# A change to a kernel

A Trainium2 kernel in raw Bass. Each change is traced through the code before it is run; then its result is given, and at the end why.

## The inputs

From the reference program:

~~~python
kernel_name = 'mk_decoder_postln_d1_seqx_r4_4ad5f7'
~~~

The reference program's inputs, by name, type and shape:

~~~text
x: float32 [16, 256, 256]
ctx_1024: float32 [16, 77, 256]
mask_BxSxS2_if1: int32 [16, 256, 77]
L0_attn_Wq: float32 [256, 1024]
L0_attn_Wk: float32 [256, 1024]
L0_attn_Wv: float32 [256, 1024]
L0_attn_Wo: float32 [1024, 256]
L0_attn_Wa: float32 [256, 16]
L0_attn_ba: float32 [16]
L0_xattn_Wq: float32 [256, 256]
L0_xattn_bq: float32 [256]
L0_xattn_Wk: float32 [256, 256]
L0_xattn_bk: float32 [256]
L0_xattn_Wv: float32 [256, 256]
L0_xattn_bv: float32 [256]
L0_xattn_Wo: float32 [256, 256]
L0_xattn_bo: float32 [256]
L0_ffn_router_w: float32 [8, 256]
L0_ffn_gate_w: float32 [8, 256, 512]
L0_ffn_gate_b: float32 [8, 512]
L0_ffn_up_w: float32 [8, 256, 512]
L0_ffn_up_b: float32 [8, 512]
L0_ffn_down_w: float32 [8, 512, 256]
L0_ffn_down_b: float32 [8, 256]
~~~

## The kernel

This version passes the check below. Parts that the changes do not touch are left out, as marked.

~~~python
from contextlib import ExitStack
import concourse.bass as bass
from concourse import mybir
F32 = mybir.dt.float32
F32R = mybir.dt.float32r
BF16 = mybir.dt.bfloat16
I32 = mybir.dt.int32
U32 = mybir.dt.uint32
ALU = mybir.AluOpType
ACT = mybir.ActivationFunctionType
AX = mybir.AxisListType
P = 128
LN_EPS = 1e-5
META = 4
class Shapes:
    def __init__(self, x, wq, ctx, gate_w):
        self.counted = []
        self.B, self.N, self.D = x.shape
        self.NB = self.N // P
        self.KC = self.D // P
        self.H = 16
        self.DH = wq.shape[1] // self.H
        self.PAIRS = self.H // 2
        self.S2 = ctx.shape[1]
        self.E, _, self.FF = gate_w.shape
    def semaphore(self, nc, name):
        self.counted.append(nc.alloc_semaphore(name))
# ... lines 28 to 32 left out
class CrossInputs:
# ... lines 34 to 39 left out
        def sb(name, shape, dt=F32):
            return ctx.enter_context(nc.sbuf_tensor(name, shape, dt))
# ... lines 42 to 62 left out
    def turn(self, pe, n, bank):
# ... lines 64 to 73 left out
        else:
            for k in range(KC):
                for half in range(2):
                    j = 2 * (n - 5) + half
                    rows, first = self.block_rows(j), (2 * k + half) * P
                    mm = pe.transpose(bank[:, first:first + rows], self.ctx_rows[0:rows, j, k * P:(k + 1) * P],
                                      ident[0:rows, 0:rows])
        return mm
    def keep(self, act, n, bank):
# ... lines 83 to 87 left out
        first = 2 * (n - 5) * P
        rows = P + self.block_rows(2 * (n - 5) + 1)
        return act.copy(self.ctxT[:, :, first:first + rows], bank.rearrange("p (k n) -> p k n", k=KC)[:, :, 0:rows])
    def load(self, sp, part):
        ctx_in, mask, wq, bq, wk, bk, wv, bv, wo, bo, router_w = self.sources
        KC, D, FULL, LEFT, loaded = self.KC, self.D, self.FULL, self.LEFT, self.loaded
        STRIPS = P // 32
        if part == 0:
            for rows, b_in in ((self.bv_rows, bv), (self.bo_rows, bo)):
                sp.dma_start(rows[:], b_in.rearrange("(a n) -> a n", a=1).to_broadcast([P, D])).then_inc(self.bias_loaded, 16)
            for n, w in enumerate((wq, wk, wv)):
                sp.dma_start(self.w_raw[n][:], w.rearrange("(k p) n -> p k n", p=P)).then_inc(loaded, 16)
            return
        if part == 1:
            ctx_flat = ctx_in.rearrange("b s d -> (b s) d")
            sp.dma_start(self.ctx_rows[:, 0:FULL, :], ctx_flat[0:FULL * P, :].rearrange("(j p) d -> p j d", p=P)).then_inc(loaded, 16)
            sp.dma_start(self.ctx_rows[0:LEFT, FULL, :], ctx_flat[FULL * P:self.ROWS, :]).then_inc(loaded, 16)
            sp.dma_start(self.mask_in[:], mask.rearrange("b (k p) s -> b p k s", p=P)[0]).then_inc(self.mask_loaded, 16)
            return
        wo_slots = self.w_raw[3][:].rearrange("p k (r t x) -> p k r t x", r=STRIPS, t=KC)
        wo_heads = wo.rearrange("(k p) (t r x) -> p k r t x", p=P, t=KC, r=STRIPS)
        for t in range(KC):
            for k in range(KC):
                sp.dma_start(wo_slots[:, k, :, t, :], wo_heads[:, k, :, t, :]).then_inc(loaded, 16)
        sp.dma_start(self.rw_rows[:], router_w).then_inc(loaded, 16)
        for col, b_in in ((self.bq_col, bq), (self.bk_col, bk)):
            sp.dma_start(col[:], b_in.rearrange("(k p) -> p k", p=P), allow_slow_non_contiguous=True).then_inc(loaded, 16)
def linear_attention(nc, sh, cross, x, wq, wk, wv, wo, wa, ba, x1_dram, x1_bo_dram):
    B, N, D, H, DH, NB, KC, PAIRS = sh.B, sh.N, sh.D, sh.H, sh.DH, sh.NB, sh.KC, sh.PAIRS
    PW = H * DH
    HALF = PW // 2
    HEADS_HALF = HALF // DH
# ... lines 120 to 125 stand in the diff
            return ctx.enter_context(nc.sbuf_tensor(name, shape, dt))
        def ps(name, shape, dt=F32):
            return ctx.enter_context(nc.psum_tensor(name, shape, dt))
        def sem(name):
            return sh.semaphore(nc, name)
        w_raw = [sb(f"a_w_raw{n}", [P, KC, PW]) for n in range(2)]
        w_hi = [sb(f"a_w_hi{n}", [P, KC, PW], F32R) for n in range(3)]
        w_lo = [sb(f"a_w_lo{n}", [P, KC, PW], F32R) for n in range(3)]
        wo_hi, wo_lo = sb("a_wo_hi", [P, PAIRS, D], F32R), sb("a_wo_lo", [P, PAIRS, D], F32R)
        wa_raw = sb("a_wa_raw", [P, KC, H])
# ... lines 136 to 142 stand in the diff
        cT = sb("a_cT", [H, N])
        c_col = [sb(f"a_c_col{n}", [P, NB, H]) for n in range(2)]
        c_rows = [sb(f"a_c_rows{n}", [P, 2, N]) for n in range(ROWS_AHEAD)]
        c_dram = nc.dram_tensor("a_c_scratch", [B, H, N], F32).ap()
        qk_exp, qk_relu = sb("a_qk_exp", [P, 2, N]), sb("a_qk_relu", [P, 2, N])
        qk = [sb(f"a_qk{g}", [P, 2, N]) for g in range(PAIRS)]
# ... lines 149 to 155 stand in the diff
        stats, mv = sb("a_stats", [P, NB, 6]), sb("a_mv", [P, NB, 2])
        ln_var, rstd = sb("a_ln_var", [P, NB]), sb("a_rstd", [P, NB])
        eps_col, den_eps = sb("a_eps_col", [P, 1]), sb("a_den_eps", [P, 1])
        x1, x1_bo = sb("a_x1", [P, NB, D]), sb("a_x1_bo", [P, NB, D])
        ps_mix = ps("a_ps_mix", [P, 512])
        ps_qk = ps("a_ps_qk", [P, 2, N])
        ps_zc = ps("a_ps_zc", [P, 512])
        ps_s = [ps(f"a_ps_s{h}", [P, 512]) for h in range(2)]
        ps_o = [ps(f"a_ps_o{n}", [P, 2, N]) for n in range(2)]
        ps_y = ps("a_ps_y", [P, NB, D])
        c_view = ps_zc[:, N:N + NB * H].rearrange("p (b h) -> p b h", b=NB)
        zT_view = ps_zc[0:H, 0:N]
        ident_ready, consts_ready = sem("a_ident_ready"), sem("a_consts_ready")
        consts_step = sem("a_consts_step")
        raw_loaded = [sem(f"a_raw_loaded{n}") for n in range(4)]
        small_loaded = sem("a_small_loaded")
        w_hi_done, w_lo_done = sem("a_w_hi_done"), sem("a_w_lo_done")
        wa_hi_done, wa_lo_done = sem("a_wa_hi_done"), sem("a_wa_lo_done")
        x_in_loaded, x_res_loaded, x1_stored = sem("a_x_in_loaded"), sem("a_x_res_loaded"), cross.x1_stored
        cross_turned, cross_kept, halves_step = sem("a_cross_turned"), sem("a_cross_kept"), sem("a_halves_step")
        pool_turns, vec_turns = sem("a_pool_turns"), sem("a_vec_turns")
        xT_made, x_hi_done, x_lo_done = sem("a_xT_made"), sem("a_x_hi_done"), sem("a_x_lo_done")
# ... lines 178 to 183 stand in the diff
        s_made = sem("a_s_made")
        decay_exp = [sem(f"a_decay_exp{h}") for h in range(2)]
        decay_masked = [sem(f"a_decay_masked{h}") for h in range(2)]
        probs_done = [sem(f"a_probs_done{h}") for h in range(2)]
        keys_summed, o_made, ln_done, rden_done = (
            sem("a_keys_summed"), sem("a_o_made"), sem("a_ln_done"), sem("a_rden_done"))
        oT_done, oT_hi_done, oT_lo_done, y_added = (
            sem("a_oT_done"), sem("a_oT_hi_done"), sem("a_oT_lo_done"), sem("a_y_added"))
        resid_done, ln_step, var_ready, rstd_step, x1_ready, x1_bo_ready = (
            sem("a_resid_done"), sem("a_ln_step"), sem("a_var_ready"), sem("a_rstd_step"), sem("a_x1_ready"), sem("a_x1_bo_ready"))
        block = ctx.enter_context(nc.Block())
        x_rows = x.rearrange("b (k p) d -> b p k d", p=P)
        x1_rows = x1_dram.rearrange("b (k p) d -> b p k d", p=P)
        x1_bo_rows = x1_bo_dram.rearrange("b (k p) d -> b p k d", p=P)
        def raw_view(n):
            return w_raw[n % 2][:] if n < 3 else w_raw[n % 2][:].rearrange("p k (g n) -> p (k g) n", n=D)
        w_parts = [(w_hi[n], w_lo[n]) for n in range(3)] + [(wo_hi, wo_lo)]
        flat_qk = ps_qk[:].rearrange("p a n -> p (a n)")
        flat_o = [t[:].rearrange("p a n -> p (a n)") for t in ps_o]
        banks = [ps_mix[:], flat_qk, ps_zc[:], ps_s[0][:], ps_s[1][:], flat_o[0], flat_o[1]]
        EARLY_TURNS = 4
        def has(b, ahead):
            return not isinstance(b, int) or 0 <= b + ahead < B
        def all_sequences(eng, sequence):
            for b in range(B):
                sequence(b, b % 2)
        def back(b, par, g, steps):
            return (b, par, g - steps) if g >= steps else (b - 1, 1 - par, g - steps + PAIRS)
        def projected_before(b, g):
            return (b + 1, g - 1) if g else (b, PAIRS - 1)
        def exists(b, g, steps):
            return g >= steps or has(b, -1)
        @block.sync
        def _(sp):
            sp.dma_start(x_in[:], x_rows[0]).then_inc(x_in_loaded, 16)
            sp.dma_start(wa_raw[:], wa.rearrange("(k p) h -> p k h", p=P)).then_inc(small_loaded, 16)
            sp.dma_start(ba_col[:], ba.rearrange("(h a) -> h a", a=1)).then_inc(small_loaded, 16)
            for n, w in enumerate((wq, wk, wv, wo)):
                if n >= 2:
                    sp.wait_ge(w_lo_done, n - 1)
                sp.dma_start(raw_view(n), w.rearrange("(k p) n -> p k n", p=P)).then_inc(raw_loaded[n], 16)
            def load_x(b):
                sp.wait_ge(xT_made, b)
                sp.dma_start(x_in[:], x_rows[b]).then_inc(x_in_loaded, 16)
            def load_residual(b):
                sp.wait_ge(resid_done, b)
                sp.dma_start(x_res[:], x_rows[b]).then_inc(x_res_loaded, 16)
            def store_x1(b):
                sp.wait_ge(x1_ready, b + 1)
                sp.dma_start(x1_rows[b], x1[:]).then_inc(x1_stored, 16)
                sp.wait_ge(x1_bo_ready, b + 1)
                sp.dma_start(x1_bo_rows[b], x1_bo[:]).then_inc(x1_stored, 16)
# ... lines 236 to 243 stand in the diff
                    sp.wait_ge(decay_exp[1], n - ROWS_AHEAD + 1)
                two_rows = c_dram[b, 2 * g:2 * g + 2, :].rearrange("(a h) n -> a (h n)", a=1)
                sp.dma_start(c_rows[n % ROWS_AHEAD][:].rearrange("p h n -> p (h n)"), two_rows.to_broadcast([P, 2 * N]))\
# ... lines 247 to 266 stand in the diff
                        sp.wait_ge(x1_stored, 32)
                        sp.dma_start(cross.x_first[:], x1_rows[0]).then_inc(cross.first_loaded, 16)
# ... lines 269 to 276 stand in the diff
        @block.gpsimd
        def _(pool):
            pool.memset(ident[:], 0.0).then_inc(consts_step, 1)
            pool.wait_ge(consts_step, 1)
            pool.affine_select(out=ident[:], in_=ident[:], compare_op=ALU.not_equal, fill=1.0, base=0,
                               pattern=[[-1, P]], channel_multiplier=1).then_inc(ident_ready, 1)
            pool.memset(ones[:], 1.0).then_inc(consts_step, 1)
            pool.memset(scan_ones[:], 1.0).then_inc(consts_step, 1)
            pool.memset(eps_col[:], LN_EPS).then_inc(consts_step, 1)
            pool.wait_ge(consts_step, 4)
            pool.memset(den_eps[:], EPS).then_inc(consts_ready, 1)
            def mask_decay(b, g):
                for h in range(2):
                    pool.wait_ge(decay_exp[h], b * PAIRS + g + 1)
                    pool.sem_inc(pool_turns, 1)
                    d = decay[h][:, :].rearrange("p (t i) -> p t i", i=P)[:, 0:3:2, :]
                    pool.affine_select(out=d, in_=d, compare_op=ALU.is_ge, fill=0.0, base=0,
                                       pattern=[[0, 2], [1, P]], channel_multiplier=-1)\
                        .then_inc(decay_masked[h], 1)
            def sum_keys(b, g):
                for h in range(2):
                    pool.wait_ge(probs_done[h], b * PAIRS + g + 1)
                pool.sem_inc(pool_turns, 1)
                pool.tensor_tensor(key_sum[:], probs[:, :, P:N], probs[:, :, N:TRI], ALU.add).then_inc(keys_summed, 1)
            def low_oT(b, g):
                pool.wait_ge(oT_hi_done, b * PAIRS + g + 1)
                pool.sem_inc(pool_turns, 1)
# ... lines 304 to 323 left out
        def _(act):
# ... lines 325 to 331 left out
            def exp_qk(b, g):
                act.wait_ge(qk_made, b * PAIRS + g + 1)
                act.wait_ge(qk_done, b * PAIRS + g)
                act.activation(qk_exp[:], ps_qk[:], ACT.Exp)
                act.activation(qk_relu[:], ps_qk[:], ACT.Relu).then_inc(qk_kept, 1)
            def log_decay(b):
                act.wait_ge(z_kept, b + 1)
                act.activation(z_exp[:], z_sb[:], ACT.Exp, scale=-1.0).then_inc(z_exp_done, 1)
                act.wait_ge(z_exp_done, b + 1)
                act.wait_ge(c_summed, b)
                act.activation(decT[:], z_exp[:], ACT.Ln, bias=1.0).then_inc(dec_done, 1)
            def keep_v(b, par, half, blk):
                act.wait_ge(v_made, b * VU + half * NB + blk + 1)
                if not isinstance(b, int) or b >= 2:
                    act.wait_ge(o_made, (b - 1) * PAIRS)
                act.copy(values[par][:, blk, half * HEADS_HALF:(half + 1) * HEADS_HALF, :],
                         ps_mix[:].rearrange("p (h d) -> p h d", d=DH)).then_inc(v_done, 1)
            def exp_decay(b, par, g):
                n = b * PAIRS + g
                rows, c_now = c_rows[n % ROWS_AHEAD], c_col[par]
                act.wait_ge(c_kept, b + 1)
                act.wait_ge(rows_loaded[n % ROWS_AHEAD], 16 * (n // ROWS_AHEAD + 1))
                for h in range(2):
                    act.wait_ge(probs_done[h], n)
                    head = 2 * g + h
                    act.activation(decay[h][:, 0:N], rows[:, h, :], ACT.Exp,
                                   bias=c_now[:, 0, head:head + 1], scale=-1.0)
                    act.activation(decay[h][:, N:TRI], rows[:, h, P:N], ACT.Exp,
                                   bias=c_now[:, 1, head:head + 1], scale=-1.0).then_inc(decay_exp[h], 1)
# ... lines 361 to 371 stand in the diff
                    act.wait_ge(y_added, b * PAIRS + g - 1)
                act.copy(oT_hi[g % 2][:], oT[g % 2][:]).then_inc(oT_hi_done, 1)
            def root(b):
                act.wait_ge(var_ready, b + 1)
                act.activation(ln_var[:], mv[:, :, 1], ACT.Ln, bias=eps_col[:]).then_inc(rstd_step, 1)
                act.wait_ge(rstd_step, 2 * b + 1)
                act.activation(rstd[:], ln_var[:], ACT.Exp, scale=-0.5).then_inc(rstd_step, 1)
            def sequence(b, par):
                for g in range(PAIRS):
                    exp_decay(b, par, g)
                    if g == 2 and has(b, 1):
                        log_decay(b + 1)
                    if g == 3 and has(b, -1):
                        root(b - 1)
                    if has(b, 1):
                        if g in (1, 2):
                            keep_v(b + 1, 1 - par, g - 1, 0)
                    if exists(b, g, 2):
                        before, _, pair = back(b, par, g, 2)
                        high_oT(before, pair)
                    if exists(b, g, 1):
                        before, _, pair = back(b, par, g, 1)
                        invert_den(before, pair)
                    if has(b, 1):
                        exp_qk(b + 1, g)
                        if g in (1, 2):
                            keep_v(b + 1, 1 - par, g - 1, 1)
# ... lines 399 to 428 left out
        def _(vec):
# ... lines 430 to 435 left out
                vec.tensor_tensor(xT_lo[:], ps_mix[:].rearrange("p (k n) -> p k n", k=KC), xT_hi[:].bitcast(F32),
                                  ALU.subtract).then_inc(x_lo_done, 1)
            def keep_z(b):
                vec.wait_ge(z_made, b + 1)
                vec.tensor_scalar(z_sb[:], zT_view, ba_shift[:, 0:1], Z_FLOOR, ALU.add, ALU.max).then_inc(z_kept, 1)
            def sum_decay(b):
                vec.wait_ge(dec_done, b + 1)
                vec.wait_ge(c_turned, b)
                vec.wait_ge(c_stored, 16 * b)
                vec.tensor_tensor_scan(cT[:], scan_ones[:], decT[:], 0.0, ALU.mult, ALU.add).then_inc(c_summed, 1)
            def keep_c(b, par):
                vec.wait_ge(c_turned, b + 1)
                if b >= 2:
                    vec.wait_ge(decay_exp[1], (b - 1) * PAIRS)
                vec.tensor_copy(c_col[par][:], c_view).then_inc(c_kept, 1)
            def finish_qk(b, g):
                vec.wait_ge(qk_kept, b * PAIRS + g + 1)
                if not isinstance(b, int) or b:
                    vec.wait_ge(s_made, (b - 1) * PAIRS + g + 1)
                vec.scalar_tensor_tensor(qk[g][:], qk_exp[:], 1.0, qk_relu[:], ALU.min, ALU.add).then_inc(qk_done, 1)
            def weigh(b, g):
                vec.wait_ge(s_made, b * PAIRS + g + 1)
                vec.wait_ge(o_made, b * PAIRS + g)
                for h in range(2):
                    vec.wait_ge(decay_masked[h], b * PAIRS + g + 1)
                    vec.tensor_tensor(probs[:, h, :], ps_s[h][:, 0:TRI], decay[h][:], ALU.mult)\
# ... lines 462 to 468 stand in the diff
            def add_residual(b):
                vec.wait_ge(y_added, (b + 1) * PAIRS)
                vec.wait_ge(x_res_loaded, 16 * (b + 1))
                vec.wait_ge(x1_ready, b)
                vec.tensor_tensor(resid[:], ps_y[:], x_res[:], ALU.add).then_inc(resid_done, 1)
                vec.wait_ge(resid_done, b + 1)
                for blk in range(NB):
                    vec.bn_stats(stats[:, blk, :], resid[:, blk, :]).then_inc(ln_step, 1)
                vec.wait_ge(ln_step, NB * b + NB)
                vec.sem_inc(vec_turns, 1)
                for blk in range(NB):
                    last = vec.bn_aggr(mv[:, blk, :], stats[:, blk, :])
                last.then_inc(var_ready, 1)
            def scale_x1(b):
                vec.wait_ge(rstd_step, 2 * b + 2)
                vec.wait_ge(x1_stored, 32 * b)
                for blk in range(NB):
                    last = vec.tensor_scalar(x1[:, blk, :], resid[:, blk, :], mv[:, blk, 0:1], rstd[:, blk:blk + 1],
                                             ALU.subtract, ALU.mult)
                last.then_inc(x1_ready, 1)
                vec.wait_ge(x1_ready, b + 1)
                if isinstance(b, int) and b == 0:
                    vec.wait_ge(cross.bias_loaded, 32)
                vec.tensor_tensor(x1_bo[:], x1[:], cross.bo_rows[:].unsqueeze(1).to_broadcast([P, NB, D]), ALU.add)\
                    .then_inc(x1_bo_ready, 1)
            def sequence(b, par):
                for g in range(PAIRS):
                    if g == 1 and has(b, 1):
                        keep_z(b + 1)
                    if g == 4 and has(b, 1):
# ... lines 499 to 509 stand in the diff
                    if g == 4 and has(b, -1):
                        scale_x1(b - 1)
                if has(b, 2):
                    x_lo(b + 2)
            low_weights(0)
            vec.wait_ge(wa_hi_done, 1)
            vec.tensor_tensor(wa_lo[:], wa_raw[:], wa_hi[:].bitcast(F32), ALU.subtract).then_inc(wa_lo_done, 1)
            vec.tensor_scalar(ba_shift[:], ba_col[:], DECAY_SHIFT, None, ALU.add).then_inc(wa_lo_done, 1)
            low_weights(1)
            x_lo(0)
            keep_z(0)
            vec.wait_ge(consts_ready, 1)
            for g in range(PAIRS - 1):
                finish_qk(0, g)
                if g in (0, 1):
                    low_weights(2 + g)
                if g == 2:
                    sum_decay(0)
                if g == 5:
                    keep_c(0, 0)
            x_lo(1)
            all_sequences(vec, sequence)
            normalise(B - 1, PAIRS - 2)
            normalise(B - 1, PAIRS - 1)
            add_residual(B - 1)
            scale_x1(B - 1)
# ... lines 536 to 543 left out
        def _(pe):
# ... lines 545 to 550 left out
            def turn_x(b):
                pe.wait_ge(x_in_loaded, 16 * (b + 1))
                pe.wait_ge(v_done, VU * b)
                for k in range(KC):
                    for blk in range(NB):
                        mm = pe.transpose(ps_mix[:, k * N + blk * P:k * N + (blk + 1) * P],
# ... lines 557 to 572 left out
            def turn_c(b):
                pe.wait_ge(c_summed, b + 1)
                for blk in range(NB):
                    mm = pe.transpose(c_view[:, blk, :], cT[:, blk * P:(blk + 1) * P], ident[0:H, 0:H])
                mm.then_inc(c_turned, 1)
            def project_v(b, half, blk):
                if (half, blk) == (0, 0):
                    pe.wait_ge(x_lo_done, b + 1)
                pe.wait_ge(v_done, VU * b + half * NB + blk)
                rows, cols = slice(blk * P, (blk + 1) * P), slice(half * HALF, (half + 1) * HALF)
                split_product(ps_mix[:], [
                    ((xT_hi[:, k, rows], xT_lo[:, k, rows]), (w_hi[2][:, k, cols], w_lo[2][:, k, cols]))
                    for k in range(KC)]).then_inc(v_made, 1)
            def score(b, g):
                pe.wait_ge(qk_done, b * PAIRS + g + 1)
                for h in range(2):
                    pe.wait_ge(probs_done[h], b * PAIRS + g)
                for out, j, i in ((slice(0, N), slice(0, P), slice(0, N)), (slice(N, TRI), slice(P, N), slice(P, N))):
                    for h in range(2):
                        rows = slice(h * DH, (h + 1) * DH)
                        mm = pe.matmul(ps_s[h][:, out], qk[g][rows, 1, j], qk[g][rows, 0, i], start=True, stop=True)
                mm.then_inc(s_made, 1)
            def weighted_values(b, par, g):
                n = b * PAIRS + g
                pe.wait_ge(v_done, VU * (b + 1))
                if exists(b, g, 2):
                    pe.wait_ge(oT_done, n - 1)
                for h in range(2):
                    pe.wait_ge(probs_done[h], n + 1)
                out = [ps_o[g % 2][h * DH:(h + 1) * DH, :, :] for h in range(2)]
                for j, keys, cols in ((0, slice(0, N), slice(0, N)), (1, slice(N, TRI), slice(P, N))):
# ... lines 604 to 614 stand in the diff
                    pe.wait_ge(resid_done, b)
                pe.wait_ge(oT_lo_done, b * PAIRS + g + 1)
                for blk in range(NB):
                    rows = slice(blk * P, (blk + 1) * P)
                    for n, (l, r) in enumerate(((oT_hi[g % 2], wo_hi), (oT_hi[g % 2], wo_lo), (oT_lo[g % 2], wo_hi))):
                        mm = pe.matmul(ps_y[:, blk, :], l[:, rows], r[:, g, :], start=(g == 0 and blk == 0 and n == 0),
                                       stop=(g == PAIRS - 1 and n == 2), skip_group_check=True)
                mm.then_inc(y_added, 1)
            def sequence(b, par):
                for g in range(PAIRS):
                    score(b, g)
                    if has(b, 1) and g in (1, 2):
                        project_v(b + 1, g - 1, 0)
                    if exists(b, g, 1):
                        weighted_values(*back(b, par, g, 1))
                    if exists(b, g, 3):
                        before, _, pair = back(b, par, g, 3)
                        add_y(before, pair)
                    if has(b, 1):
                        project_qk(b + 1, g)
                        if g == 0:
                            project_z(b + 1)
                        if g in (1, 2):
                            project_v(b + 1, g - 1, 1)
                        if g == 5:
                            turn_c(b + 1)
                if has(b, 2):
# ... lines 642 to 671 left out
def cross_attention(nc, sh, cross, x1_dram, x1_bo_dram, mask, x2_dram, sum_dram, logits_all):
    B, N, D, H, NB, KC, S2, E = sh.B, sh.N, sh.D, sh.H, sh.NB, sh.KC, sh.S2, sh.E
    DK = D // H
# ... lines 675 to 678 left out
    PAD = 80
    HH = H // 2
# ... lines 681 to 683 left out
    CHUNKS = H * PAD // P
# ... lines 685 to 689 left out
    with ExitStack() as ctx:
        def sb(name, shape, dt=F32):
            return ctx.enter_context(nc.sbuf_tensor(name, shape, dt))
        def ps(name, shape, dt=F32):
            return ctx.enter_context(nc.psum_tensor(name, shape, dt))
        def sem(name):
            return sh.semaphore(nc, name)
# ... lines 697 to 707 left out
        xT, qT = sb("b_xT", [P, KC, N]), sb("b_qT", [P, KC, N])
        probs = [[sb(f"b_probs{n}_{blk}", [P, H, PAD]) for blk in range(NB)] for n in range(2)]
        top, den, rden = ([[sb(f"b_{x}{n}_{blk}", [P, H]) for blk in range(NB)] for n in range(2)]
                          for x in ("top", "den", "rden"))
        pT = [sb(f"b_pT{n}", [P, CHUNKS, N]) for n in range(2)]
        oT = sb("b_oT", [P, 2, N])
# ... lines 714 to 717 left out
        x2, x2T = sb("b_x2", [P, NB, D]), sb("b_x2T", [P, KC, N])
# ... lines 719 to 722 left out
        ps_m = ps("b_ps_m", [P, 2, N])
        ps_o = ps("b_ps_o", [P, 2, N])
        ps_lg = ps_m[:, 0, 0:NB * E].rearrange("p (n e) -> p n e", n=NB)
        mask_loaded = cross.mask_loaded
        k_banks = [t[:].rearrange("p a n -> p (a n)") for t in (ps_o, ps_m)]
# ... lines 728 to 741 left out
        exp_done, den_done, rden_done, p_normed = sem("b_exp_done"), sem("b_den_done"), sem("b_rden_done"), sem("b_p_normed")
# ... lines 743 to 749 left out
        x2_rows = x2_dram[0:B * N, 0:D].rearrange("(b k p) d -> b p k d", b=B, p=P)
        sum_rows = sum_dram[0:B * N, :].rearrange("(b k p) d -> b p k d", b=B, p=P)
# ... lines 752 to 762 left out
        def has(b, ahead):
            return not isinstance(b, int) or 0 <= b + ahead < B
# ... lines 765 to 773 left out
        def _(sp):
            def load_x(b):
                if not isinstance(b, int) or b > 1:
                    sp.wait_ge(xT_made, b)
                sp.dma_start(x_in[:], x1_rows[b]).then_inc(x_in_loaded, 16)
# ... lines 779 to 803 left out
            load_x(1)
# ... lines 805 to 809 left out
            for n in range(B * N, x2_dram.shape[0], P):
# ... lines 811 to 817 left out
            load_x(2)
# ... lines 819 to 822 left out
            def sequence(b, par, turn):
                if has(b, 2) and has(b, -1):
                    load_k(b + 2, par)
                    load_x(b + 2)
# ... lines 827 to 836 left out
            sp.wait_ge(spare_stored, 32 * ((x2_dram.shape[0] - B * N) // P))
            sp.wait_ge(x2_stored, 32 * B)
        @block.gpsimd
        def _(pool):
# ... lines 841 to 846 left out
            def over_keys(cols):
                return cols[:].unsqueeze(2).to_broadcast([P, H, S2])
            def shift(b, par, blk):
                pool.wait_ge(top_done, unit(b, blk) + 1)
                p = probs[par][blk][:, :, 0:S2]
                pool.tensor_tensor(p, p, over_keys(top[par][blk]), ALU.subtract).then_inc(shifted, 1)
            def weigh(b, par, blk):
                pool.wait_ge(rden_done, unit(b, blk) + 1)
                p = probs[par][blk][:, :, 0:S2]
                pool.tensor_tensor(p, p, over_keys(rden[par][blk]), ALU.mult).then_inc(p_normed, 1)
# ... lines 857 to 865 left out
            for blk in range(NB):
                pool.memset(probs[0][blk][:], 0.0).then_inc(probs_cleared, 1)
# ... lines 868 to 873 left out
            for blk in range(NB):
                pool.memset(probs[1][blk][:], 0.0).then_inc(probs_cleared, 1)
# ... lines 876 to 878 left out
        def _(act):
            def keep_k(n):
# ... lines 881 to 883 left out
                for side in range(HT):
                    ins = act.activation(k_all[:, t, c * SEQS:(c + 1) * SEQS, side, :], k_cols, ACT.Identity,
                                         bias=bk_masked[:, side, t:t + 1], scale=pair_mask[:, side:side + 1])
# ... lines 887 to 892 left out
            def keep_q(b):
# ... lines 894 to 896 left out
                for t in range(KC):
                    ins = act.activation(qT[:, t, :], ps_m[:, t, :], ACT.Identity, bias=bq_col[:, t:t + 1])
                ins.then_inc(q_kept, 1)
            def exponentials(b, par, blk):
                act.wait_ge(shifted, unit(b, blk) + 1)
                p = probs[par][blk][:, :, 0:S2]
                act.activation(p, p, ACT.Exp).then_inc(exp_done, 1)
# ... lines 904 to 912 left out
            def keep_oT(b):
# ... lines 914 to 916 left out
                act.copy(oT[:], ps_o[:]).then_inc(oT_kept, 1)
            def normalise(b):
                act.wait_ge(var_ready, b + 1)
                act.activation(ln_var[:], mv[:, :, 1], ACT.Ln, bias=eps_col[:]).then_inc(rstd_step, 1)
                act.wait_ge(rstd_step, 4 * b + 1)
                act.activation(rstd[:], ln_var[:], ACT.Exp, scale=-0.5).then_inc(rstd_step, 1)
                act.wait_ge(rstd_step, 4 * b + 2)
                act.activation(minus_rstd[:], rstd[:], ACT.Copy, scale=-1.0).then_inc(rstd_step, 1)
                act.wait_ge(rstd_step, 4 * b + 3)
                for blk in range(NB):
                    ins = act.activation(shift[:, blk:blk + 1], mv[:, blk, 0:1], ACT.Copy, scale=minus_rstd[:, blk:blk + 1])
# ... lines 928 to 932 left out
                for blk in range(NB):
                    ins = act.activation(x2[:, blk, :], resid[:, blk, :], ACT.Identity, bias=shift[:, blk:blk + 1],
                                         scale=rstd[:, blk:blk + 1])
# ... lines 936 to 988 left out
        def _(vec):
# ... lines 990 to 1008 left out
            def keep_scores(b, par, blk):
# ... lines 1010 to 1016 left out
                for r in range(TILES):
                    ins = vec.scalar_tensor_tensor(
                        probs[par][blk][:, SLOTS * r:SLOTS * (r + 1), 0:S2],
# ... lines 1020 to 1023 left out
                vec.tensor_reduce(top[par][blk][:], probs[par][blk][:, :, 0:S2], AX.X, ALU.max).then_inc(top_done, 1)
            def sums(b, par, blk):
                n = unit(b, blk)
                vec.wait_ge(exp_done, n + 1)
                vec.tensor_reduce(den[par][blk][:], probs[par][blk][:, :, 0:S2], AX.X, ALU.add).then_inc(den_done, 1)
                vec.wait_ge(den_done, n + 1)
                vec.reciprocal(rden[par][blk][:], den[par][blk][:]).then_inc(rden_done, 1)
            def add_residual(b):
# ... lines 1032 to 1035 left out
                vec.tensor_tensor(resid[:], ps_o[:], x_bo[:], ALU.add).then_inc(y_kept, 1)
# ... lines 1037 to 1075 left out
        def _(pe):
# ... lines 1077 to 1139 left out
            def turn_probs(b, par, blk, groups):
# ... lines 1141 to 1144 left out
                flat = probs[par][blk][:].rearrange("p h k -> p (h k)")
# ... lines 1146 to 1152 left out
            def weigh_values(b, par, turn):
# ... lines 1154 to 1157 left out
                for t in range(2):
                    if t:
                        pe.wait_ge(pT_kept, NG * unit(b, NB))
                    for i in range(3):
                        for side in range(2):
                            mm = pe.matmul(ps_o[side * VC:(side + 1) * VC, t, :], v_now[par][:, t, 3 * side + i, :],
                                           pT[par][:, 5 * t + 2 * side + i, :], start=(i == 0), stop=(i == 2))
                mm.then_inc(o_made, 1)
            def project_o(b):
                pe.wait_ge(oT_kept, b + 1)
                for blk in range(NB):
                    for t in range(2):
                        mm = pe.matmul(ps_o[:, blk, :], oT[:, t, blk * P:(blk + 1) * P], woT[:, t, :], start=(t == 0), stop=(t == 1))
# ... lines 1171 to 1234 left out
class Plan:
    def __init__(self, sh):
        self.T, self.HALF = 512, 256
        self.SHIFT = self.T.bit_length() - 1
        self.TOKENS = sh.B * sh.N
# ... lines 1240 to 1266 left out
def route_tokens(nc, sh, plan, logits, slot_col, slot_row, counts, x2_dram, expert_of, tile_table):
    E, D = sh.E, sh.D
    NBK, T, HALF, BIGS, TILES = plan.BLOCKS, plan.T, plan.HALF, plan.BIGS, plan.TILES
    with ExitStack() as ctx:
        def sb(name, shape, dt=F32):
            return ctx.enter_context(nc.sbuf_tensor(name, shape, dt))
        def sem(name):
            return sh.semaphore(nc, name)
        shifted, probs, rest = sb("r_shifted", [P, NBK, E]), sb("r_probs", [P, NBK, E]), sb("r_rest", [P, NBK, E])
# ... lines 1276 to 1280 left out
        order = sb("r_order", [P, E])
# ... lines 1282 to 1285 left out
        before, ones = sb("r_before", [P, P], BF16), sb("r_ones", [P, P], BF16)
# ... lines 1287 to 1313 left out
        def _(pool):
# ... lines 1315 to 1320 left out
            pool.memset(ones[:], 1.0).then_inc(consts_step, 1)
# ... lines 1322 to 1327 left out
            pool.affine_select(out=before[:], in_=ones[:], compare_op=ALU.is_gt, fill=0.0, base=0,
                               pattern=[[1, P]], channel_multiplier=-1).then_inc(consts_ready, 1)
        @block.scalar
        def _(act):
# ... lines 1332 to 1335 left out
            act.activation(probs[:], shifted[:], ACT.Exp).then_inc(exp_done, 1)
# ... lines 1337 to 1341 left out
        def _(pe):
# ... lines 1343 to 1345 left out
            pe.matmul(ps_rank[:, 1, :], ones[:], by_expert, start=True, stop=True).then_inc(ranked, 1)
            pe.matmul(ps_rank[:, 0, :], before[:], by_expert, start=True, stop=True).then_inc(ranked, 1)
        @block.vector
        def _(vec):
# ... lines 1350 to 1361 left out
            link(vec.tensor_reduce(col[:], probs[:], AX.X, ALU.add))
            link(vec.reciprocal(rcol[:], col[:]))
            link(vec.tensor_tensor(probs[:], probs[:], over(rcol[:]), ALU.mult))
            vec.wait_ge(floats_ready, 2)
            for k, pool_of in ((0, probs), (1, rest)):
# ... lines 1367 to 1371 left out
                if k == 0:
                    vec.tensor_scalar(meta[:, :, 2], col[:], -1.0, float(E), ALU.mult, ALU.add)
                    link(vec.scalar_tensor_tensor(rest[:], picked[:, 0, :, :], -2.0, probs[:], ALU.mult, ALU.add))
# ... lines 1375 to 1433 left out
def run_experts(nc, sh, plan, ident, x2_dram, slot_col, slot_row, counts, expert_of, tile_table, gate_w, gate_b, up_w, up_b, down_w, down_b, sum_dram):
    E, D, FF, KC = sh.E, sh.D, sh.FF, sh.KC
    T, BIGS, TILES = plan.T, plan.BIGS, plan.TILES
    blocks, first_block = plan.blocks, plan.first_block
    TB, FC = T // P, FF // P
    NBK, COLS = plan.BLOCKS, plan.COLS
    HOT = 8
    BATCHES = 2 * NBK // HOT
    with ExitStack() as ctx:
        def sb(name, shape, dt=F32):
            return ctx.enter_context(nc.sbuf_tensor(name, shape, dt))
        def ps(name, shape, dt=F32):
            return ctx.enter_context(nc.psum_tensor(name, shape, dt))
        def sem(name):
            return sh.semaphore(nc, name)
# ... lines 1449 to 1456 left out
        bias = [sb(f"e_bias{n}", [P, 2, FC]) for n in range(2)]
# ... lines 1458 to 1501 left out
        def has(t, ahead):
            return not isinstance(t, int) or 0 <= t + ahead < TILES
# ... lines 1504 to 1506 left out
        def _(sp):
# ... lines 1508 to 1510 left out
            def experts(t, first, count, loads):
                sp.dma_start(where[0:1, 0:count], tile_table[0:1, bass.ds(t + first, count)]).then_inc(where_loaded, 16)
# ... lines 1513 to 1522 left out
            def load_biases(e, t, par):
# ... lines 1524 to 1526 left out
                sp.dma_start(bias[par][:], bias_table[:, :, bass.ds(e, 1), :].rearrange("p n a f -> p n (a f)"))\
# ... lines 1528 to 1588 left out
        def _(act):
# ... lines 1590 to 1605 left out
            def tile(t, par, turn):
                rows = blocks(t) * P
                def gates(f):
# ... lines 1609 to 1611 left out
                    act.activation(gate[n][:, 0:rows], ps_g[n][:, 0:rows], ACT.Silu, bias=bias[par][:, 0, f:f + 1]).then_inc(gate_done[n], 1)
# ... lines 1613 to 1617 left out
                def scale_y(blk):
                    act.wait_ge(y_kept[blk % 2], rounds(t - 1) + blk // 2 + 1)
                    act.activation(y_out[1 - par][:, blk, :], y_out[1 - par][:, blk, :], ACT.Copy,
                                   scale=share[1 - par][:, blk:blk + 1]).then_inc(y_scaled, 1)
# ... lines 1622 to 1645 left out
            for i in range(BATCHES):
                first = i % (BATCHES // 2) * HOT
# ... lines 1648 to 1650 left out
                for j in range(HOT):
                    ins = act.activation(col_hot[i % 2][:, j, :], col_is[i % 2][:, j, :], ACT.Copy, scale=number[:, first + j:first + j + 1])
# ... lines 1653 to 1659 left out
            for blk in range(blocks(last)):
                act.wait_ge(y_kept[blk % 2], rounds(last) + blk // 2 + 1)
                act.activation(y_out[last % 2][:, blk, :], y_out[last % 2][:, blk, :], ACT.Copy,
                               scale=share[last % 2][:, blk:blk + 1]).then_inc(y_scaled, 1)
        @block.vector
        def _(vec):
# ... lines 1666 to 1703 left out
            def tile(t, par, turn):
                rows = blocks(t) * P
                def hidden(f):
# ... lines 1707 to 1710 left out
                    vec.scalar_tensor_tensor(hid[f][:, 0:rows], ps_u[n][:, 0:rows], bias[par][:, 1, f:f + 1], gate[n][:, 0:rows],
# ... lines 1712 to 1733 left out
            for i in range(BATCHES):
                k, first = i // (BATCHES // 2), i % (BATCHES // 2) * HOT
                if i >= 2:
                    vec.wait_ge(hot_used, i - 1)
                vec.tensor_tensor(col_is[i % 2][:], count[:, 0:COLS].unsqueeze(1).to_broadcast([P, HOT, COLS]),
                                  slot_col[:, k, first:first + HOT].unsqueeze(2).to_broadcast([P, HOT, COLS]), ALU.is_equal)\
                    .then_inc(hot_marked, 1)
                vec.tensor_tensor(row_hot[i % 2][:], count[:].unsqueeze(1).to_broadcast([P, HOT, P]),
                                  slot_row[:, k, first:first + HOT].unsqueeze(2).to_broadcast([P, HOT, P]), ALU.is_equal)\
# ... lines 1743 to 1759 left out
        def _(pe):
# ... lines 1761 to 1770 left out
            def gate_up(t, par, f):
# ... lines 1772 to 1774 left out
                for out, first in ((ps_g[n], 0), (ps_u[n], FF)):
                    cols = slice(first + f * P, first + (f + 1) * P)
# ... lines 1777 to 1813 left out
def combine(nc, sh, plan, sum_dram, out):
    D, NBK = sh.D, plan.BLOCKS
# ... lines 1816 to 1819 left out
    with ExitStack() as ctx:
        def sb(name, shape, dt=F32):
            return ctx.enter_context(nc.sbuf_tensor(name, shape, dt))
        def sem(name):
            return sh.semaphore(nc, name)
# ... lines 1825 to 1829 left out
        eps_ready, counted, var_ready, ln_done, rstd_ready, shift_ready = (
# ... lines 1831 to 1872 left out
        def _(act):
            act.preload_act_table_set("natural_log_exp_and_others")
            act.wait_ge(eps_ready, 1)
            def root(i):
                act.wait_ge(var_ready, i + 1)
                act.activation(ln_var[:, cols(i)], mv[:, cols(i), 1], ACT.Ln, bias=eps_col[:]).then_inc(ln_done, 1)
                act.wait_ge(ln_done, i + 1)
                act.activation(rstd[:, cols(i)], ln_var[:, cols(i)], ACT.Exp, scale=-0.5).then_inc(rstd_ready, 1)
            def normalise(i):
                act.wait_ge(shift_ready, i + 1)
                for j in ON_ACT:
                    n = i * G + j
                    ins = act.activation(rows[i][:, j, :], rows[i][:, j, :], ACT.Identity, bias=shift[:, n:n + 1], scale=rstd[:, n:n + 1])
# ... lines 1886 to 1909 left out
        def sb(name, shape, dt=F32):
            return ctx.enter_context(nc.sbuf_tensor(name, shape, dt))
# ... lines 1912 to 1942 left out
~~~

## The check

Each version is built for the chip and then run in the instruction-level simulator with its race detector on. The run must end, and the outputs must be finite and agree with the reference within bounds. A version can fail by a data race, a semaphore race, a deadlock, NaN or inf, wrong values, a read of memory that it has not written, or a refusal by the build. The simulator fills memory that was never written with NaN and refuses most reads of bytes that still belong to an earlier tile. The race detector takes semaphore waits and drains, with what follows from them, as order. Queue order serves between TensorE's matmuls and transposes, except in the row-tile case below; on another engine it does not order a compute instruction's write after an earlier compute instruction's read, whatever the distance. It also counts as data races, when nothing orders them, two engines on one PSUM bank and 32-partition quadrant, reads included; two matmuls from different row tiles of one tiling mode into one bank and quadrant; and two Pool instructions in which different Q7 cores both read or both write the same 16 partitions, the cores being counted from each operand's start partition. A wait on an engine's compute instruction covers its earlier compute instructions. Most reads of SBUF or PSUM bytes last written under another tensor's name are refused, padding included.

## Change 1, to the kernel above

~~~diff
--- before.py
+++ after.py
@@ -120,6 +120,7 @@
     VU = 2 * NB
     TRI = N + P
     ROWS_AHEAD = 4
+    DENS = P // 4
     DECAY_SHIFT, EPS, Z_FLOOR = 2.0, 1e-6, -80.0
     with ExitStack() as ctx:
         def sb(name, shape, dt=F32):
@@ -136,7 +137,7 @@
         wa_hi, wa_lo = sb("a_wa_hi", [P, KC, H], F32R), sb("a_wa_lo", [P, KC, H], F32R)
         ba_col, ba_shift = sb("a_ba_col", [H, 1]), sb("a_ba_shift", [H, 1])
         ident = cross.ident
-        ones, scan_ones = sb("a_ones", [P, DH]), sb("a_scan_ones", [H, N])
+        ones, scan_ones = sb("a_ones", [P, DENS]), sb("a_scan_ones", [H, N])
         x_in, x_res = sb("a_x_in", [P, NB, D]), sb("a_x_res", [P, NB, D])
         xT_hi, xT_lo = sb("a_xT_hi", [P, KC, N], F32R), sb("a_xT_lo", [P, KC, N], F32R)
         z_sb, z_exp, decT = sb("a_z", [H, N]), sb("a_z_exp", [H, N]), sb("a_decT", [H, N])
@@ -149,7 +150,8 @@
         values = [sb(f"a_values{n}", [P, NB, H, DH]) for n in range(2)]
         decay = [sb(f"a_decay{h}", [P, TRI]) for h in range(2)]
         probs, key_sum = sb("a_probs", [P, 2, TRI]), sb("a_key_sum", [P, 2, P])
-        ln_den, rden = sb("a_ln_den", [P, N]), [sb(f"a_rden{n}", [P, N]) for n in range(2)]
+        ln_den, rden_row = sb("a_ln_den", [P, P]), [sb(f"a_rden_row{n}", [P, P]) for n in range(2)]
+        rden = [sb(f"a_rden{n}", [P, N]) for n in range(2)]
         oT = [sb(f"a_oT{n}", [P, N]) for n in range(2)]
         oT_hi, oT_lo = ([sb(f"a_oT_{x}{n}", [P, NB * P], F32R) for n in range(2)] for x in ("hi", "lo"))
         resid = sb("a_resid", [P, NB, D])
@@ -178,6 +180,7 @@
         z_made, z_kept, z_exp_done, dec_done = sem("a_z_made"), sem("a_z_kept"), sem("a_z_exp_done"), sem("a_dec_done")
         c_summed, c_stored = sem("a_c_summed"), sem("a_c_stored")
         c_turned, c_kept = sem("a_c_turned"), sem("a_c_kept")
+        rden_spread = [sem(f"a_rden_spread{n}") for n in range(2)]
         rows_loaded = [sem(f"a_rows_loaded{n}") for n in range(ROWS_AHEAD)]
         qk_made, qk_kept, qk_done = sem("a_qk_made"), sem("a_qk_kept"), sem("a_qk_done")
         v_made, v_done = sem("a_v_made"), sem("a_v_done")
@@ -236,8 +239,17 @@
             def store_c(b):
                 sp.wait_ge(c_summed, b + 1)
                 sp.dma_start(c_dram[b], cT[:]).then_inc(c_stored, 16)
-            def spread_c(b, g):
-                n = b * PAIRS + g
+            def spread_den(n):
+                sp.wait_ge(rden_done, n + 1)
+                if n >= 2:
+                    sp.wait_ge(oT_done, n - 1)
+                for t in range(4):
+                    h, half = t // 2, t % 2
+                    for first in range(h * DH, (h + 1) * DH, DENS):
+                        sp.dma_start(rden[n % 2][first:first + DENS, half * P:(half + 1) * P],
+                                     rden_row[n % 2][t * DENS:(t + 1) * DENS, :]).then_inc(rden_spread[n % 2], 16)
+            def spread_c(n):
+                b, g = n // PAIRS, n % PAIRS
                 if g == 0:
                     sp.wait_ge(c_stored, 16 * (b + 1))
                 if n >= ROWS_AHEAD:
@@ -247,20 +259,20 @@
                     .then_inc(rows_loaded[n % ROWS_AHEAD], 16)
             def sequence(b):
                 for g in range(PAIRS):
-                    ahead = b * PAIRS + g + ROWS_AHEAD - 1
-                    if g and ahead < B * PAIRS:
-                        spread_c(ahead // PAIRS, ahead % PAIRS)
-                    if g == 0:
-                        if b + 2 < B:
-                            load_x(b + 2)
-                        if ahead < B * PAIRS:
-                            spread_c(ahead // PAIRS, ahead % PAIRS)
+                    n = b * PAIRS + g
+                    spread_den(n)
+                    if n + ROWS_AHEAD < B * PAIRS and g != 4:
+                        spread_c(n + ROWS_AHEAD)
+                    if g == 0 and b + 2 < B:
+                        load_x(b + 2)
                     if g == 1 and b < cross.LOAD_PARTS:
                         cross.load(sp, b)
                     if g == 3 and b >= 1:
                         load_residual(b)
                     if g == 4 and b + 1 < B:
                         store_c(b + 1)
+                    if g == 5 and b + 1 < B:
+                        spread_c(n + ROWS_AHEAD - 1)
                     if g == 6 and b >= 1:
                         store_x1(b - 1)
                     if (b, g) == (cross.LOAD_PARTS, 7):
@@ -269,8 +281,8 @@
             load_x(1)
             load_residual(0)
             store_c(0)
-            for g in range(ROWS_AHEAD - 1):
-                spread_c(0, g)
+            for n in range(ROWS_AHEAD):
+                spread_c(n)
             for b in range(B):
                 sequence(b)
             store_x1(B - 1)
@@ -361,11 +373,11 @@
             def invert_den(b, g):
                 n = b * PAIRS + g
                 act.wait_ge(o_made, n + 1)
-                act.activation(ln_den[:], ps_o[g % 2][:, 1, :], ACT.Ln, bias=den_eps[:]).then_inc(ln_done, 1)
+                act.activation(ln_den[:], ps_o[g % 2][:, 1, 0:P], ACT.Ln, bias=den_eps[:]).then_inc(ln_done, 1)
                 act.wait_ge(ln_done, n + 1)
                 if exists(b, g, 2):
                     act.wait_ge(oT_done, n - 1)
-                act.activation(rden[g % 2][:], ln_den[:], ACT.Exp, scale=-1.0).then_inc(rden_done, 1)
+                act.activation(rden_row[g % 2][:], ln_den[:], ACT.Exp, scale=-1.0).then_inc(rden_done, 1)
             def high_oT(b, g):
                 act.wait_ge(oT_done, b * PAIRS + g + 1)
                 if exists(b, g, 2):
@@ -462,7 +474,7 @@
                         .then_inc(probs_done[h], 1)
             def normalise(b, g):
                 n = b * PAIRS + g
-                vec.wait_ge(rden_done, n + 1)
+                vec.wait_ge(rden_spread[g % 2], 128 * (n // 2 + 1))
                 if exists(b, g, 2):
                     vec.wait_ge(oT_lo_done, n - 1)
                 vec.tensor_tensor(oT[g % 2][:], ps_o[g % 2][:, 0, :], rden[g % 2][:], ALU.mult).then_inc(oT_done, 1)
@@ -499,11 +511,11 @@
                         sum_decay(b + 1)
                     if g == 7 and has(b, 1):
                         keep_c(b + 1, 1 - par)
+                    if g == 0 or has(b, 1):
+                        finish_qk(*projected_before(b, g))
                     if exists(b, g, 2):
                         before, _, pair = back(b, par, g, 2)
                         normalise(before, pair)
-                    if g == 0 or has(b, 1):
-                        finish_qk(*projected_before(b, g))
                     weigh(b, g)
                     if g == 2 and has(b, -1):
                         add_residual(b - 1)
@@ -604,11 +616,11 @@
                     for h in range(2):
                         pe.matmul(out[h][:, 0, cols], values[par][:, j, 2 * g + h, :], probs[:, h, keys],
                                   start=(j == 0), stop=(j == 1), skip_group_check=True)
-                for h in range(2):
-                    pe.matmul(out[h][:, 1, 0:P], ones[:], probs[:, h, 0:P], start=True, stop=True)
+                dens = [ps_o[g % 2][t * DENS:(t + 1) * DENS, 1, 0:P] for t in range(4)]
                 pe.wait_ge(keys_summed, n + 1)
                 for h in range(2):
-                    mm = pe.matmul(out[h][:, 1, P:N], ones[:], key_sum[:, h, :], start=True, stop=True)
+                    pe.matmul(dens[2 * h], ones[:], probs[:, h, 0:P], start=True, stop=True, tile_position=(0, 2 * h * DENS))
+                    mm = pe.matmul(dens[2 * h + 1], ones[:], key_sum[:, h, :], start=True, stop=True, tile_position=(0, (2 * h + 1) * DENS))
                 mm.then_inc(o_made, 1)
             def add_y(b, g):
                 if g == 0:
~~~

### Trace

1. Inventory, in diff order.
   - `DENS = P // 4` = 32. `ones` becomes [128, 32].
   - `ln_den` shrinks to [128, 128], `rden_row[0..1]` [128, 128] are new, and `rden` stays [128, 256].
   - Two semaphores `rden_spread[0..1]` are added.
   - SP gains `spread_den(n)`, and `spread_c` takes a flat n.
   - SP's `sequence` is reordered: look-ahead goes from 3 to 4, with exceptions at g = 4 and g = 5. The prologue spreads four rows.
   - ACT `invert_den` reads `ps_o[..][:, 1, 0:P]` and writes `rden_row`.
   - VectorE `normalise` waits on `rden_spread`, and `finish_qk` moves before `normalise`.
   - PE writes the denominators as four 32-column tiles.

2. Sizes. Two heads of DH rows fill 128 partitions, so DH = 64. TRI = N + P with `x_in` in NB blocks; `ps_qk` and `ps_o` [P, 2, N] viewed as banks give N = 256, TRI = 384. PAIRS = 8. SBUF growth is 1024 - 512 - 128 = 384 bytes per partition, which is small.

3. PE denominators. `dens[t]` covers partitions 32t to 32t+31, columns 256 to 383 of the bank. Each matmul has stationary [128, 32], moving [128, 128] and `tile_position=(0, 32t)`. Output start partitions 0, 32, 64 and 96 match the column tile, as the Trainium skill's TensorE page requires. All have row tile 0, so there is no row-tile conflict. Does `start=True` spoil the numerators in the same bank? It clears bits, not data (the skill's PSUM page), and both numerator passes precede it in PE order; nothing accumulates afterwards. Each dens group is one matmul in its own quadrant. Columns 384 to 511 are no longer written, and the only readers are `[:, 1, 0:P]` and `[:, 0, :]`, so no unwritten read arises.

4. Mapping. `dens[2h]` takes `probs[:, h, 0:P]` (first queries), and `dens[2h+1]` takes `key_sum` (second queries). `spread_den` uses h = t // 2, half = t % 2. t = 1 copies rows 32:64 to `rden[0:32, 128:256]` and `rden[32:64, 128:256]`; t = 2 copies rows 64:96 to `rden[64:96, 0:128]` and `rden[96:128, 0:128]`. All 128 × 256 values are filled. Values are right.

5. Spread counts. 4 × 2 = 8 DMAs give 128. `normalise` waits for `128 * (n // 2 + 1)`: n = 0 → 128, n = 2 → 256, n = 7 → 512. Can n + 2 increments meet n's wait? `spread_den(n+2)` waits `oT_done` ≥ n + 1, so `normalise(n)` has completed. The count is exact.

6. Reuse of the row buffers. `invert_den(n)` waits `oT_done` ≥ n - 1, so `normalise(n-2)` is done, which waited for the full spread of n - 2; overwriting `rden_row[n%2]` is ordered. For `ln_den`, Ln(n-1) in ACT iteration n follows `high_oT(n-2)`, whose `oT_done` wait implies the spread of n - 2, hence `rden_done` for Exp(n-2). The chain survives through the DMA. The `rden` rewrite is held by `sp.wait_ge(oT_done, n - 1)`.

7. Deadlock question. SP iteration n blocks first on `rden_done` n + 1, made in ACT iteration n + 1, which needs rows n + 1. Those come from `spread_c(n+1)` in SP iteration n - 3 (or the prologue for n + 1 ≤ 3). For (b+1, 0), index 8b + 8, the copy is issued at SP iteration 8b + 5, which needs ACT only up to iteration 8b + 6. VectorE iteration n waits for the spread of n - 2, which needs ACT iteration n - 1. The moved `finish_qk` waits for ACT's `exp_qk` from iteration n - 1. No cycle appears in the printed lines.

8. SP look-ahead across a sequence boundary, b = 0:
   - g = 3, n = 3: `spread_c(7)`, sequence 0.
   - g = 4, n = 4: skipped by `g != 4`; then `store_c(1)` waits `c_summed` ≥ 2 and issues `c_dram[1]` ← `cT`, incrementing `c_stored` to 32 on completion.
   - g = 5, n = 5: `spread_den(5)`; then `n + ROWS_AHEAD < B * PAIRS and g != 4` holds, so `spread_c(9)` runs, with b = 1, g = 1. Only afterwards does `spread_c(n + ROWS_AHEAD - 1)` = `spread_c(8)` run, with g = 0.

   Inside `spread_c`, `sp.wait_ge(c_stored, 16 * (b + 1))` stands under `if g == 0`. So `spread_c(9)` skips it and reads `c_dram[1, 2:4, :]`, bytes written by `store_c(1)`. The wait for 32 is reached one call too late. In the old order index 8 came at g = 5 and index 9 at g = 6, behind that wait.

9. Does something else order the store before `spread_c(9)`? Its remaining wait is `decay_exp[1]` ≥ 6, ACT's exponentials of pair 5, which read sequence 0 rows. `spread_den(5)` waits `rden_done` ≥ 6 and `oT_done` ≥ 4; these descend from `o_made`, `probs_done` and `keys_summed` of sequence 0. The VectorE wait on `c_stored` is in `sum_decay(b)`: `16 * b`. `sum_decay(1)` asks for 16, i.e. the store of sequence 0 only; 32 is asked for in `sum_decay(2)`, in VectorE sequence 1. `turn_c(1)` waits `c_summed`, not the store. No printed wait observes the completion of `store_c(1)`. Left-out PE and ACT lines are unseen, but no printed use of `c_stored` is on those engines.

10. Does the shared SP queue help? The skill's DMA page says two DMAs through one engine or queue are not ordered, and a reader must wait on the writer's completion semaphore. So write `c_dram[1]` and read of its rows 2 and 3 are unordered in DRAM. The same recurs for each b with b + 1 < B. The prologue is clean, since `spread_c(0)` waits for 16 before indices 1 to 3.

11. Weighing. The column tiles, spread mapping, counts and buffer reuse hold. The fault is the read-after-write on `c_dram[b + 1]` at g = 5. Values would probably be right in simulated time, yet the missing order exists on every schedule, so the race detector is expected to report it first.

Verdict before the run: it fails with a data race (chance of passing: 5 in 100).

### Result

The version failed with a data race.

~~~text
RaceCondition: Single-core race (core 0)
READ(a_c_scratch) without proper synchronization with prior op WRITE(a_c_scratch) that updates a_c_stored to 32, but this READ only waited on a_c_stored >= 16. Both are SDMA packets (numbered per (queue, engine) ring, over the whole run, in the order their producers registered them): prior is packets on HWDGE queue of SP (qSPDynamicHW) engines 0,1,2,3,4,5,6,7,8,9,10,11,12,13,14,15 (#64 on engine 0); current is packets on HWDGE queue of SP (qSPDynamicHW) engines 0,1,2,3,4,5,6,7,8,9,10,11,12,13,14,15 (#73 on engine 0): the two DMAs spray these bytes over their engines differently (or the simulat [cut]
Prior Instruction I-136 :  SP DMACopy wait:S[a_c_summed]>=2 out=[dt.float32@a_c_scratch_set+4096:[[256, 16], [1, 256]]] in=[dt.float32@a_cT_set:[[256, 16], [1, 256]]] queue=qSPDynamicHW mode=Copy oob_is_err=True cce_op=AluOpType.bypass single_packet=False ant_dge_precooked=True  update:S[a_c_stored]+=16
Current Instruction I-148 :  SP DMACopy wait:S[a_decay_exp1]>=6 out=[dt.float32@a_c_rows1_set:[[512, 128], [1, 512]]] in=[dt.float32@a_c_scratch_set+4608:[[0, 128], [1, 512]]] queue=qSPDynamicHW mode=Copy oob_is_err=True cce_op=AluOpType.bypass single_packet=False ant_dge_precooked=True  update:S[a_rows_loaded1]+=16
~~~

## Trying a fix

Steps 8 to 10 found this. I-136 is `store_c(1)`, raising `a_c_stored` to 32; I-148 is `spread_c(9)`, reading from 4608 into `a_c_rows1` after only `a_decay_exp1` >= 6. At g = 5 `spread_c(8)`, which waits for 32, must come first. The message is cut.

~~~diff
--- before.py
+++ after.py
@@ -262,4 +262,6 @@
                     n = b * PAIRS + g
                     spread_den(n)
+                    if g == 5 and b + 1 < B:
+                        spread_c(n + ROWS_AHEAD - 1)
                     if n + ROWS_AHEAD < B * PAIRS and g != 4:
                         spread_c(n + ROWS_AHEAD)
@@ -272,6 +274,4 @@
                     if g == 4 and b + 1 < B:
                         store_c(b + 1)
-                    if g == 5 and b + 1 < B:
-                        spread_c(n + ROWS_AHEAD - 1)
                     if g == 6 and b >= 1:
                         store_x1(b - 1)
~~~

Each SP iteration with g = 5 now reaches the `c_stored` wait in `spread_c(8b + 8)` before it reads any row of the next sequence, so both copies follow the completed store. Counts per slot of `rows_loaded` stay the same. The waits for pairs 8b + 4 and 8b + 5 now come in ascending order, and neither needs row 8b + 8, so no cycle arises. The remaining risk is a later fault, in the sequence turns or the left-out tail, that the first stop hid. Chance of passing: 87 in 100.

The patched version passed the check.

The run confirms that the new call order passes the check; the patched version was not run on a chip. It cures the fault: only the order of two copies changes, so the look-ahead survives. Two phrases of the try need correcting. "must come first" is too strong: the `c_stored` wait outside `if g == 0:` would also serve. "Each SP iteration with g = 5" leaves out that the last sequence makes neither call.

## Why change 1 failed

The deciding rule is in the Trainium skill's page on DMA: one queue does not order a read after an earlier DMA's write; a wait on the completion semaphore does. Before the change, the index with the conditional wait was always issued first, and that alone protected the later rows. A chip is exposed too. No chip run is shown; stale rows are perhaps rare there, since `spread_den(5)` and its waits stand in between.

The trace in hindsight. Steps 8 to 10 decided it: the call order at g = 5, the wait hidden under `if g == 0`, and the lack of order between two DMAs of one queue. The 16 in `sum_decay(1)`, the spread total of 128 per pair and the growth of 384 bytes hold when recounted. Step 9 left unseen PE and ACT lines open; the message settles that no wait there supplied the order. Step 3 claims more than the printed lines show when it calls `[:, 1, 0:P]` and `[:, 0, :]` the only readers: `banks` also lists both `ps_o` tensors through `flat_o`, and the calls that use `banks` are left out. The patched version keeps the column tiles, the eight copies and the row reuse, so its pass supports steps 3 to 7 as far as the check reaches.

To carry over. When a change alters the order in which calls are issued, for example through a new look-ahead distance, list the calls in their new issue order and check that the call carrying a conditional wait still comes before every other call that relies on it. Sharing a DMA queue does not replace that wait.
